# A change to a kernel

A Trainium2 kernel in raw Bass. Each change is traced through the code before it is run; then its result is given, and at the end why.

## The inputs

From the reference program:

~~~python
kernel_name = 'mk_seq_preln_d2_jaxref_r8_1abd85'
~~~

The reference program's inputs, by name, type and shape:

~~~text
L0_attn_z: float32 [2, 1024, 128]
L0_attn_wq: float32 [128, 64]
L0_attn_wk: float32 [128, 64]
L0_attn_wv: float32 [128, 64]
L0_attn_fcq_w: float32 [64, 1024]
L0_attn_fcq_b: float32 [1024]
L0_attn_fck_w: float32 [64, 1024]
L0_attn_fck_b: float32 [1024]
L0_attn_fcv_w: float32 [64, 1024]
L0_attn_fcv_b: float32 [1024]
L0_attn_fco_w: float32 [1024, 128]
L0_attn_fco_b: float32 [128]
L0_ffn_router_w: float32 [8, 128]
L0_ffn_up_proj: float32 [8, 128, 256]
L0_ffn_down_proj: float32 [8, 128, 128]
L1_attn_W_kv_down: float32 [128, 128]
L1_attn_W_k_up: float32 [128, 128]
L1_attn_W_v_up: float32 [128, 128]
L1_attn_W_q: float32 [128, 128]
L1_attn_W_q_rope: float32 [128, 32]
L1_attn_W_k_rope: float32 [128, 32]
L1_attn_W_o: float32 [128, 128]
L1_ffn_Wr1: float32 [128, 32]
L1_ffn_br1: float32 [32]
L1_ffn_Wr2: float32 [32, 8]
L1_ffn_br2: float32 [8]
L1_ffn_Ws1: float32 [128, 512]
L1_ffn_bs1: float32 [512]
L1_ffn_Ws2: float32 [512, 128]
L1_ffn_bs2: float32 [128]
L1_ffn_We1: float32 [8, 128, 512]
L1_ffn_be1: float32 [8, 512]
L1_ffn_We2: float32 [8, 512, 128]
L1_ffn_be2: float32 [8, 128]
~~~

## The kernel

This version passes the check below. Parts that the changes do not touch are left out, as marked.

~~~python
import numpy as np
from contextlib import ExitStack
import concourse.bass as bass
from concourse import mybir
F32 = mybir.dt.float32
F32R = mybir.dt.float32r
U32 = mybir.dt.uint32
ACT = mybir.ActivationFunctionType
ALU = mybir.AluOpType
AX = mybir.AxisListType
ds, ts = bass.ds, bass.ts
P = 128
E = 128
B, T = 2, 1024
N = B * T
NT = N // P
TT = T // P
BLK = 512
NBLK = N // BLK
TPB = BLK // P
EPS = 1e-5
NEXP, TOPK = 8, 2
H0, D0 = 16, 64
PAIRS = H0 // 2
STEPS0 = B * PAIRS
H1, D1, DR = 16, 8, 32
QUADS = H1 // 4
STEPS1 = B * QUADS
# ... lines 29 to 36 left out
        ins = nc.vector.bn_stats(m.stats[:, t, :], m.x[:, t, :])
# ... lines 38 to 40 left out
        ins = nc.vector.bn_aggr(m.mv[:, t, :], m.stats[:, t, :])
# ... lines 42 to 48 left out
def normalise_block(nc, v, m, j, xn_ready, transposed):
    if j >= 2:
        v.wait_ge(transposed, j - 1)
    for t in range(TPB):
        at = TPB * j + t
        ins = nc.vector.tensor_scalar(m.xn[:, j % 2, t, :], m.x[:, at, :], m.mv[:, at, 0:1], m.rstd[:, at:at + 1],
                                      ALU.subtract, ALU.mult)
# ... lines 56 to 61 left out
        ins = nc.tensor.transpose(tr[j % 2][:, ts(t, P)], m.xn[:, j % 2, t, :], m.ident[:, :])
# ... lines 63 to 69 left out
def l0_prologue(nc, m, d):
    with ExitStack() as ctx:
        def sb(name, shape, dt=F32):
            return ctx.enter_context(nc.sbuf_tensor(name, shape, dt))
        def pb(name, shape):
            return ctx.enter_context(nc.psum_tensor(name, shape, F32))
# ... lines 76 to 82 left out
        one = sb("one", [D0, 1])
# ... lines 84 to 96 left out
        def sem(name):
            return m.ctx.enter_context(nc.semaphore(name))
# ... lines 99 to 131 left out
        def _(v):
# ... lines 133 to 144 left out
            nc.vector.tensor_tensor(bqk[:, :], bq[:, :], bk[:, :], ALU.mult).then_inc(prod_ready, 1)
            for a in range(3):
                v.wait_ge(wc_hi, a + 1)
                lo, n = groups[a][0], len(groups[a])
                nc.vector.tensor_tensor(m.w_all[:, lo:lo + n, 1, :, :],
                                        product(a)[:, :, 0:D0].unsqueeze(2).to_broadcast([P, n, 2, D0]),
                                        m.w_all[:, lo:lo + n, 0, :, :], ALU.subtract).then_inc(wc_split, 1)
# ... lines 152 to 163 left out
        def _(pool):
            nc.gpsimd.memset(m.eps[:, :], EPS).then_inc(set_up, 1)
            nc.gpsimd.memset(one[:, :], 1.0).then_inc(set_up, 1)
            nc.gpsimd.memset(shift_w[:, :].bitcast(F32), 0.0).then_inc(set_up, 1)
        @block.scalar
        def _(act):
            act.wait_ge(set_up, 1)
            deviation(nc, act, m)
            def copy_xt(j):
# ... lines 173 to 175 left out
                nc.scalar.copy(xt[j % 2][:, :], tr[j % 2][:, :]).then_inc(xt_ready, 1)
            copy_xt(0)
            for a in range(3):
                act.wait_ge(wc_filled, a + 1)
                lo, n = groups[a][0], len(groups[a])
                if a == 0:
                    act.wait_ge(set_up, 3)
                nc.scalar.copy(shift_w[:, lo:lo + n], product(a)[:, :, D0]).then_inc(wc_split, 1)
                nc.scalar.copy(m.w_all[:, lo:lo + n, 0, :, :],
                               product(a)[:, :, 0:D0].unsqueeze(2).to_broadcast([P, n, 2, D0])).then_inc(wc_hi, 1)
            for j in range(NBLK):
# ... lines 187 to 190 left out
                nc.scalar.copy(m.aq[:, cols], lat[0][:, :]).then_inc(hi_done, 1)
                act.wait_ge(lat_filled, 2 * j + 2)
                nc.scalar.copy(m.kb[D0:P, cols], lat[1][D0:P, :]).then_inc(hi_done, 1)
                nc.scalar.copy(m.ak[0:D0, cols], lat[1][0:D0, :]).then_inc(hi_done, 1)
                act.wait_ge(vlat_filled, j + 1)
                nc.scalar.copy(m.c_all[:, ds(TPB * j, TPB), :], vlat[:, :, 0:D0]).then_inc(vlat_read, 1)
# ... lines 197 to 202 left out
        def _(pe):
# ... lines 204 to 233 left out
            nc.tensor.matmul(vlat[0:H0, 1, 0:1], bqk[:, :], one[:, :], start=True, stop=True).then_inc(tail_filled, 1)
# ... lines 235 to 242 left out
            for h in range(H0):
                lo = D0 * (h % 2)
# ... lines 245 to 265 left out
    for kt in range(TT):
# ... lines 267 to 274 left out
FIRST_UNITS = step_units(True, False)
# ... lines 276 to 283 left out
RING = 3
def ring_of_pairs():
    tiles = [("UNIT", u) for u in range(len(in_psum(FIRST_UNITS)))]
# ... lines 287 to 289 left out
                tiles.append(("ST", 2 * TT * n + 2 * rest[0] + rest[1]))
            elif what == "UNIT" and rest[0] not in "rn":
                tiles.append(("UNIT", place(n, tuple(rest))))
    last = first_of(STEPS0)
    return tiles + [("UNIT", last), ("UNIT", last + 1)]
LAST_UNITS = [("l", 0), ("r", 0), ("n", 0), ("g", 0)]
def l0_attention(nc, m, d):
    with ExitStack() as ctx:
        def sb(name, shape, dt=F32):
            return ctx.enter_context(nc.sbuf_tensor(name, shape, dt))
        def sem(name):
            return m.ctx.enter_context(nc.semaphore(name))
        R2 = range(2)
        qq = [[sb(f"qq{a}{h}", [P, T], F32R) for h in R2] for a in R2]
        q2 = [[sb(f"q2_{a}{h}", [P, T], F32R) for h in R2] for a in R2]
        prob = [sb(f"prob{s}", [P, 2, T]) for s in range(4)]
# ... lines 306 to 318 left out
        pair = [ctx.enter_context(nc.psum_tensor(f"pair{i}", [P, 2, BLK], F32)) for i in range(RING)]
        tiles = ring_of_pairs()
        turn = {tile: i for i, tile in enumerate(tiles)}
        def buffer(kind, at):
            return pair[turn[(kind, at)] % RING]
        def await_buffer(pe, kind, at):
            i = turn[(kind, at)]
            if i >= RING:
                before, count = tiles[i - RING]
                pe.wait_ge(exp_done if before == "ST" else read, count + 1)
# ... lines 329 to 332 left out
        st_filled, exp_done, pv_done, ut_ready = sem("st_filled"), sem("exp_done"), sem("pv_done"), sem("ut_ready")
        summed, norm_done = sem("summed"), sem("norm_done")
        block = ctx.enter_context(nc.Block())
        def batch(k):
            return T * (k // PAIRS)
        @block.sync
        def _(sp):
# ... lines 340 to 344 left out
            def rows(k, u):
                sp.wait_ge(read, u + 1)
                for h in R2:
                    sp.dma_start(q2[k % 2][h][0:1, :].bitcast(F32), mrow[TT * h:TT * (h + 1), :].bitcast(F32)
                                 ).then_inc(row_loaded, 16)
                    head = 2 * (k % PAIRS) + h
                    sp.dma_start(q2[k % 2][h][1:2, :].bitcast(F32), d["shift"][k // PAIRS, head:head + 1, :]
                                 ).then_inc(row_loaded, 16)
            def sums(k, u):
# ... lines 354 to 358 left out
                sp.dma_start(d["sums"].rearrange("a (p f) -> (a p) f", f=2 * T // P), inv_c[:, :]).then_inc(sums_moved, 16)
# ... lines 360 to 378 left out
        def _(pool):
# ... lines 380 to 389 left out
            for n in range(STEPS0):
                total = psum_k[n % 2]
                for kt in range(1, TT):
                    for h in R2:
                        pool.wait_ge(exp_done, 2 * TT * n + 2 * kt + 1 + 1)
                        if kt == 1:
                            if h == 0 and n >= 2:
                                pool.wait_ge(filled, place(n - 1, ("l", 0)) + 1)
                            nc.gpsimd.tensor_tensor(total[:, h, :], prob[0][:, h, :], prob[1][:, h, :],
                                                    ALU.add).then_inc(summed, 1)
                        else:
                            pool.wait_ge(summed, per * n + 2 * (kt - 2) + h + 1)
                            nc.gpsimd.tensor_tensor(total[:, h, :], total[:, h, :], prob[kt % 4][:, h, :],
                                                    ALU.add).then_inc(summed, 1)
        @block.scalar
        def _(act):
            def project(k, j, u):
                act.wait_ge(filled, u + 1)
                for h in R2:
                    head = 2 * (k % PAIRS) + h
                    nc.scalar.activation(qq[k % 2][h][:, ts(j, BLK)], buffer("UNIT", u)[:, h, :], ACT.Identity,
                                         bias=m.q_bias[:, head:head + 1]).then_inc(hi_done, 1)
            def keep_product(s, j):
# ... lines 413 to 415 left out
                nc.scalar.copy(ut[:, ts(j, BLK)], pv[:, ts(j, BLK)]).then_inc(ut_ready, 1)
# ... lines 417 to 419 left out
            for n in range(STEPS0):
                for what, *rest in step_script(n):
# ... lines 422 to 428 left out
                    else:
                        kt, j = rest
                        at = 2 * TT * n + 2 * kt + j
                        act.wait_ge(st_filled, at + 1)
# ... lines 433 to 438 left out
                        nc.scalar.activation(prob[kt % 4][:, :, ts(j, BLK)], buffer("ST", at)[:, :, :], ACT.Exp,
                                             scale=D0 ** -0.5).then_inc(exp_done, 1)
# ... lines 441 to 443 left out
        def _(v):
            def unit(kind, x, u, k):
                buf = buffer("UNIT", u)
                if kind == "q":
                    cols = ts(x, BLK)
                    for h in R2:
                        head = 2 * (k % PAIRS) + h
# ... lines 451 to 455 left out
                elif kind == "s":
                    v.wait_ge(filled, u + 1)
                    nc.vector.reduce_max(mx[:, x % 2, :, x // 2], buf[:, :, :], AX.X).then_inc(read, 1)
# ... lines 459 to 462 left out
                elif kind == "m":
                    v.wait_ge(row_loaded, 80 * k + 16)
                    v.wait_ge(filled, u + 1)
                    nc.vector.scalar_tensor_tensor(mrow[:, :], buf[0:2 * TT, 0, 0:P], -1.0, tcol[:, :],
                                                   ALU.mult, ALU.subtract).then_inc(read, 1)
                elif kind == "l":
                    v.wait_ge(filled, u + 1)
                    nc.vector.tensor_copy(rsum[:, :], buf[:, 0, :]).then_inc(read, 1)
# ... lines 471 to 473 left out
                elif kind == "n":
                    v.wait_ge(sums_moved, 64 * (k + 1))
                    v.wait_ge(ut_ready, 2 * (k + 1))
                    nc.vector.tensor_tensor(on[:, :], ut[:, :], rb[:, :], ALU.mult).then_inc(norm_done, 1)
# ... lines 478 to 493 left out
        def _(pe):
            def unit(kind, x, u, k):
                buf = buffer("UNIT", u)
                await_buffer(pe, "UNIT", u)
                if kind == "q":
                    cols = ds(batch(k) + BLK * x, BLK)
                    for h in R2:
                        head = 2 * (k % PAIRS) + h
# ... lines 502 to 505 left out
                elif kind == "s":
                    t, half = x // 2, x % 2
                    if half == 0 and t % TPB == 0:
                        pe.wait_ge(hi_done, 4 * k + 2 * (t // TPB) + 2)
# ... lines 510 to 529 left out
            def product(s, kt, j):
                pe.wait_ge(exp_done, 2 * TT * s + 2 * kt + j + 1)
# ... lines 532 to 541 left out
            for n in range(STEPS0):
                for what, *rest in step_script(n):
# ... lines 544 to 550 left out
                    else:
# ... lines 552 to 555 left out
                        at = 2 * TT * n + 2 * kt + j
                        await_buffer(pe, "ST", at)
                        for h in R2:
                            buf = buffer("ST", at)[:, h, :]
# ... lines 560 to 562 left out
                        ins.then_inc(st_filled, 1)
# ... lines 564 to 568 left out
def residual_out(nc, m, d):
    with ExitStack() as ctx:
        ob = ctx.enter_context(nc.sbuf_tensor("ob", [P, BLK], F32))
        tr = ctx.enter_context(nc.psum_tensor("trr", [P, TPB, P], F32))
        def sem(name):
            return m.ctx.enter_context(nc.semaphore(name))
# ... lines 575 to 593 left out
        def _(v):
            for j in range(NBLK):
                v.wait_ge(transposed, j + 1)
                xs = m.x[:, TPB * j:TPB * (j + 1), :]
                nc.vector.tensor_tensor(xs, tr[:, :, :], xs, ALU.add).then_inc(added, 1)
# ... lines 599 to 612 left out
        for at in range(0, size, width):
# ... lines 614 to 619 left out
def router(nc, m, d, layer, w_dram, w1_dram, b1_dram, b2_dram):
    L = str(layer)
    with ExitStack() as ctx:
        def sb(name, shape, dt=F32):
            return ctx.enter_context(nc.sbuf_tensor(name + "_r" + L, shape, dt))
        def sem(name):
            return m.ctx.enter_context(nc.semaphore(name + "_r" + L))
# ... lines 627 to 646 left out
        step, shifted, exp_done, gate_ready = sem("step"), sem("shifted"), sem("exp_done"), sem("gate_ready")
# ... lines 648 to 656 left out
        def _(sp):
            sp.dma_start(wr[:, :], w_dram).then_inc(loaded, 16)
            sp.dma_start(iota[:, :], d["iota"]).then_inc(loaded, 16)
            if layer == 1:
                for dst, src in ((wr1, w1_dram), (br1, b1_dram), (br2, b2_dram)):
                    sp.dma_start(dst[:, :], src).then_inc(loaded, 16)
            for (whole, _, _), (src, _, _) in zip(m.split, sources):
                sp.dma_start(whole[:, :, :], src).then_inc(experts_loaded, 16)
# ... lines 665 to 682 left out
        def _(v):
            count = [0]
            def link(ins):
                count[0] += 1
                ins.then_inc(step, 1)
                v.wait_ge(step, count[0])
# ... lines 689 to 707 left out
            v.wait_ge(exp_done, 1)
# ... lines 709 to 724 left out
            else:
                nc.vector.tensor_tensor(col[:, 3, :], top[:, :, 1], top[:, :, 0], ALU.subtract).then_inc(shifted, 1)
                v.wait_ge(exp_done, 2)
# ... lines 728 to 737 left out
            nc.vector.tensor_tensor(gate[:, :, :], gate[:, :, :], oh[:, :, :], ALU.add).then_inc(gate_ready, 1)
# ... lines 739 to 743 left out
        def _(act):
            def split_lead(start, end):
                for whole, lead, _ in chunks[start:end]:
                    nc.scalar.copy(lead, whole).then_inc(w_lead, 1)
# ... lines 748 to 750 left out
            for j in range(NBLK):
                act.wait_ge(transposed, j + 1)
                nc.scalar.copy(m.xt_all[:, ts(j, BLK)], tr[j % 2][:, :]).then_inc(xt_ready, 1)
# ... lines 754 to 760 left out
            nc.scalar.activation(ex[:, :, :], lg[:, :, :], ACT.Exp).then_inc(exp_done, 1)
            if layer == 1:
                act.wait_ge(shifted, 2)
                nc.scalar.activation(col[:, 7, :], col[:, 3, :], ACT.Exp, scale=1.0 / TOPK).then_inc(exp_done, 1)
            split_lead(first_chunks, len(chunks))
        @block.tensor
        def _(pe):
            pe.wait_ge(loaded, 16 * n_loads)
            transpose_block(nc, pe, m, 0, tr, xn_ready, xt_ready, transposed)
            for j in range(NBLK):
# ... lines 771 to 779 left out
                src = m.xt_all if layer == 0 else hr
# ... lines 781 to 788 left out
def experts0(nc, m, d):
    with ExitStack() as ctx:
        def sb(name, shape, dt=F32):
            return ctx.enter_context(nc.sbuf_tensor(name, shape, dt))
        def pb(name, shape):
            return ctx.enter_context(nc.psum_tensor(name, shape, F32))
        def sem(name):
            return m.ctx.enter_context(nc.semaphore(name))
# ... lines 797 to 800 left out
        rest = [sb(f"hid0_rest{i}", [P, BLK], F32R) for i in range(R)]
# ... lines 802 to 814 left out
        def _(pe):
            with pe.Fori(0, NBLK) as j:
# ... lines 817 to 822 left out
                for e in range(NEXP):
                    if e >= 2:
                        pe.wait_ge(hid_done, NEXP * j + e - 1)
                    for half, h in ((0, h1), (1, h2)):
                        part = ts(half, P)
# ... lines 828 to 840 left out
        def _(act):
            with act.Fori(0, NBLK) as j:
                def leading(e):
# ... lines 844 to 846 left out
                    nc.scalar.copy(lead[e % R][:, :], hid[e % R][:, :]).then_inc(lead_done, 1)
# ... lines 848 to 856 left out
                nc.scalar.copy(ob[:, :], out[:, :]).then_inc(ob_ready, 1)
# ... lines 858 to 865 left out
        def _(v):
            with v.Fori(0, NBLK) as j:
                v.wait_ge(m.spread, 16 * (j + 1))
                for e in range(NEXP):
                    at = NEXP * j + e
                    v.wait_ge(up_done, at + 1)
                    if e >= R:
                        v.wait_ge(rest_done, at - R + 1)
                    nc.vector.tensor_tensor(hid[e % R][:, :], h2[e % 2][:, :], m.gb[:, j % 2, e, :], ALU.mult
                                            ).then_inc(gated, 1)
                    v.wait_ge(gated, at + 1)
                    v.wait_ge(silu_done, at + 1)
# ... lines 878 to 881 left out
                nc.vector.tensor_tensor(xs, tr[:, :, :], xs, ALU.add).then_inc(added, 1)
def l1_prologue(nc, m, d):
    with ExitStack() as ctx:
        def sb(name, shape, dt=F32):
            return ctx.enter_context(nc.sbuf_tensor(name, shape, dt))
        def pb(name, shape):
            return ctx.enter_context(nc.psum_tensor(name, shape, F32))
        def sem(name):
            return m.ctx.enter_context(nc.semaphore(name))
# ... lines 891 to 896 left out
        ca, cb, rot, low = ([sb(f"{n}{i}", [P, BLK]) for i in range(2)] for n in ("ca", "cb", "rot", "low"))
        hi = [sb(f"hi1_{i}", [P, BLK], F32R) for i in range(2)]
# ... lines 899 to 911 left out
        def _(sp):
            for dst, src in ((wkv, d["wkv"]), (wv, d["wv1"]), (m.coef, d["coef"])):
                sp.dma_start(dst[:, :], src).then_inc(loaded, 16)
            for dst, src in ((wrope, d["wrope"]), (cs, d["cs"]), (masks, d["masks"]), (m.wk_all, d["wk1"]), (m.wq_all, d["wq1"])):
                sp.dma_start(dst[:, :, :], src).then_inc(loaded, 16)
# ... lines 917 to 924 left out
        def _(v):
            layernorm_statistics(nc, v, m)
            def rotate(u):
# ... lines 928 to 931 left out
                nc.vector.tensor_tensor(ca[u % 2][:, :], rp[u % 2][0][:, :], cs[:, 0, pos], ALU.mult)
                nc.vector.tensor_tensor(cb[u % 2][:, :], rp[u % 2][1][:, :], cs[:, 1, pos], ALU.mult).then_inc(r_read, 1)
                v.wait_ge(r_read, u + 1)
                nc.vector.tensor_tensor(rot[u % 2][:, :], ca[u % 2][:, :], cb[u % 2][:, :], ALU.add
                                        ).then_inc(rot_step, 1)
            def pack(u):
                v.wait_ge(hi_ready, u + 1)
                _, dst, n = rotary[u % 2]
                nc.vector.scalar_tensor_tensor(dst[:, ts(u // 2, BLK)], hi[u % 2][:, :].bitcast(F32),
                                               m.coef[:, 3 + 2 * n:4 + 2 * n], low[u % 2][:, :], ALU.mult, ALU.add
# ... lines 942 to 946 left out
            nc.vector.tensor_copy(m.identr[:, :], m.ident[:, :])
            nc.vector.tensor_copy(m.maskr[:, :, :], masks[:, :, :]).then_inc(m_ready, 1)
            for j in range(NBLK):
# ... lines 950 to 955 left out
                for t in range(TPB):
                    ins = nc.vector.tensor_copy(m.v_all[:, j // 2, :, TPB * (j % 2) + t, :, 0:D1],
                                                vp[:, t, :].rearrange("p (q g d) -> p q g d", q=QUADS, d=D1))
# ... lines 959 to 963 left out
        def _(act):
            deviation(nc, act, m)
            def copy_xt(j):
                act.wait_ge(transposed, j + 1)
                nc.scalar.copy(m.xt_all[:, ts(j, BLK)], tr[j % 2][:, :]).then_inc(xt_ready, 1)
            copy_xt(0)
            act.wait_ge(loaded, 16 * 8)
            for j in range(NBLK):
# ... lines 972 to 974 left out
                nc.scalar.copy(m.ck_all[:, ts(j, BLK)], ckp[:, :]).then_inc(ck_ready, 1)
                for u in (2 * j, 2 * j + 1):
# ... lines 977 to 980 left out
                    nc.scalar.activation(low[u % 2][:, :], rot[u % 2][:, :], ACT.Copy, scale=m.coef[:, c:c + 1])
                    nc.scalar.copy(hi[u % 2][:, :], rot[u % 2][:, :]).then_inc(hi_ready, 1)
        @block.tensor
        def _(pe):
            transpose_block(nc, pe, m, 0, tr, xn_ready, xt_ready, transposed)
            pe.wait_ge(loaded, 16 * 8)
            for j in range(NBLK):
                if j + 1 < NBLK:
                    transpose_block(nc, pe, m, j + 1, tr, xn_ready, xt_ready, transposed)
                pe.wait_ge(xt_ready, j + 1)
                if j:
                    pe.wait_ge(ck_ready, j)
                nc.tensor.matmul(ckp[:, :], wkv[:, :], m.xt_all[:, ts(j, BLK)], start=True, stop=True
                                 ).then_inc(ck_filled, 1)
                for u in (2 * j, 2 * j + 1):
                    if u % 2:
                        pe.wait_ge(ck_ready, j + 1)
                        if j:
                            pe.wait_ge(v_read, j)
                        for t in range(TPB):
                            ins = nc.tensor.matmul(vp[:, t, :], m.ck_all[:, ts(TPB * j + t, P)], wv[:, :],
                                                   start=True, stop=True)
                        ins.then_inc(v_filled, 1)
                    if u >= 2:
                        pe.wait_ge(r_read, u - 1)
                    src, _, n = rotary[u % 2]
                    for s in range(2):
                        ins = nc.tensor.matmul(rp[u % 2][s][:, :], wrope[:, 2 * n + s, :], src[:, ts(j, BLK)],
                                               start=True, stop=True)
                    ins.then_inc(r_filled, 1)
def s_width(t):
    return (t + 1) * P
EARLY1 = [("e", t, pair) for t in range(TPB) for pair in range(2)]
# ... lines 1014 to 1066 stand in the diff
def l1_attention(nc, m, d):
    with ExitStack() as ctx:
        def sb(name, shape, dt=F32):
            return ctx.enter_context(nc.sbuf_tensor(name, shape, dt))
        def sem(name):
            return m.ctx.enter_context(nc.semaphore(name))
        R2, R4 = range(2), range(4)
        HEAD = 3 * DR
        ROW = HEAD + 3 * D1
        kk = [sb(f"l1_kk{a}", [P, 4, T], F32R) for a in R2]
        qq = [sb(f"l1_qq{a}", [P, 4, T], F32R) for a in R2]
# ... lines 1078 to 1110 stand in the diff
                    pe.wait_ge(halves, project_units[count])
                else:
                    pe.wait_ge(read, read_count[count])
        @block.sync
        def _(sp):
            def load_heads(k, j):
# ... lines 1117 to 1123 stand in the diff
                                     src[32 * h:32 * (h + 1), half].bitcast(F32)).then_inc(heads_loaded[j], 16)
            def load_rope(k, j):
                sp.dma_start(qq[k % 2][0:HEAD, :, ts(j, BLK)].bitcast(F32),
                             m.qr[0:HEAD, ds(batch(k) + BLK * j, BLK)].unsqueeze(1)
                             .to_broadcast([HEAD, 4, BLK]).bitcast(F32)).then_inc(rope_loaded[j], 16)
            def max_rows(k, x):
                sp.wait_ge(read, read_count[place1(k - 1, ("m", x, 0))])
                sp.dma_start(qq[k % 2][ROW:ROW + 1, 2 * x:2 * x + 2, :].bitcast(F32), mrow[x][:, :].bitcast(F32)
                             ).then_inc(row_loaded[x], 16)
            for k in R2:
                for j in R2:
                    load_rope(k, j)
                    sp.wait_ge(rope_loaded[j], 16 * (k + 1))
            for k in R2:
                for j in R2:
                    load_heads(k, j)
            for x in R2:
# ... lines 1141 to 1147 stand in the diff
                if n + 1 < STEPS1:
# ... lines 1149 to 1155 stand in the diff
            for j in R2:
                sp.wait_ge(rope_loaded[j], 16 * len(ROPE_FILLS))
                sp.wait_ge(heads_loaded[j], 128 * STEPS1)
            for x in R2:
# ... lines 1160 to 1176 stand in the diff
                    act.wait_ge(read, read_count[place1(k, ("t", 0, 0))])
# ... lines 1178 to 1201 stand in the diff
        def _(pool):
            def copy_rope(k, j):
                for g in R4:
# ... lines 1205 to 1235 stand in the diff
                if kind == "e":
                    nc.vector.reduce_max(mx[:, 2 * b:2 * b + 2, a],
                                         buf[:, :].rearrange("p (h n) -> p h n", h=2)[:, :, 0:s_width(a)], AX.X
                                         ).then_inc(read, 1)
                elif kind == "s":
                    nc.vector.reduce_max(mx[:, b, a:a + 1], buf[:, 0:s_width(a)], AX.X).then_inc(read, 1)
                elif kind == "m":
                    if n + 1:
                        v.wait_ge(row_loaded[a], 16 * (n + 1))
                    nc.vector.tensor_scalar(mrow[a][:, :], buf[0:2 * TT, 0:P], -1.0, None, ALU.mult).then_inc(read, 1)
                else:
                    k = n - 1
                    parts = buf[:, :].rearrange("p (t g c) -> p t g c", t=TT, g=4)
                    nc.vector.reciprocal(rs[:, :, :], parts[:, :, :, D1]).then_inc(rs_ready, 1)
                    v.wait_ge(rs_ready, k + 1)
                    nc.vector.tensor_tensor(m.attn[:, ds(TT * (k // QUADS), TT), k % QUADS, :, :], parts[:, :, :, 0:D1],
                                            rs[:, :, :].unsqueeze(3).to_broadcast([P, TT, 4, D1]),
                                            ALU.mult).then_inc(read, 1)
            nc.vector.memset(pv[:, :], 0.0).then_inc(pv_cleared, 1)
            for u, (kind, a, b) in enumerate(START1):
                unit(kind, a, b, u, -1)
            for n in range(STEPS1):
                for kind, a, b in units_of1(n):
                    unit(kind, a, b, place1(n, (kind, a, b)), n)
            unit("t", 0, 0, first_of1(STEPS1), STEPS1)
        @block.tensor
        def _(pe):
            def score(out, k, g, t, width):
                nc.tensor.matmul(out[:, 0:min(width, BLK)], qq[k % 2][:, g, ts(t, P)],
                                 kk[k % 2][:, g, 0:min(width, BLK)], start=True, stop=(width > BLK))
                if width > BLK:
                    nc.tensor.matmul(out[:, BLK:width], qq[k % 2][:, g, ts(t, P)], kk[k % 2][:, g, BLK:width],
                                     start=True, stop=False)
                return nc.tensor.matmul(out[:, width - P:width], m.identr[:, :], m.maskr[:, 0, :], start=False, stop=True)
            def unit(kind, a, b, u, n):
# ... lines 1271 to 1281 stand in the diff
                        pe.wait_ge(rope_loaded[0], 16 * rope_fills(k))
                        pe.wait_ge(rope_copied, 8 * rope_fills(k) - 4)
                        pe.wait_ge(heads_loaded[0], 128 * (k + 1))
                    for h in R2:
                        ins = score(buf[:, ts(h, BLK)], k, 2 * b + h, a, s_width(a))
                elif kind == "s":
                    k = n + 1
                    if a == TPB and b == 0:
                        pe.wait_ge(rope_loaded[1], 16 * rope_fills(k))
                        pe.wait_ge(rope_copied, 8 * rope_fills(k))
                        pe.wait_ge(heads_loaded[1], 128 * (k + 1))
                    ins = score(buf, k, b, a, s_width(a))
                elif kind == "m":
                    pe.wait_ge(read, read_count[place1(n, ("s", TT - 1, 2 * a + 1))])
                    ins = nc.tensor.matmul(buf[0:2 * TT, 0:P], mx[:, 2 * a:2 * a + 2, :].rearrange("p h t -> p (h t)"),
                                           m.ident[:, :], start=True, stop=True)
                else:
                    pe.wait_ge(ut_ready, n)
                    for t in range(TT):
                        ins = nc.tensor.transpose(buf[:, ts(t, P)], ut[:, ts(t, P)], m.ident[:, :])
# ... lines 1302 to 1308 stand in the diff
                        else:
                            pe.wait_ge(pv_cleared, 1)
                lo, hi_ = q_pieces(kt)[piece]
                for g in R4:
                    ins = nc.tensor.matmul(pv[32 * g:32 * g + 2 * D1, lo:hi_],
                                           m.v_all[:, k // QUADS, k % QUADS, kt, g, :], prob[kt % 2][:, g, lo:hi_],
                                           start=(kt == 0), stop=(kt == TT - 1 or (kt == 3 and lo < BLK)))
                if piece == len(q_pieces(kt)) - 1:
                    ins.then_inc(pv_done, 1)
            for u, (kind, a, b) in enumerate(START1):
                unit(kind, a, b, u, -1)
            for n in range(STEPS1):
                for what, *rest in script1(n):
                    if what == "UNIT":
                        unit(*rest, place1(n, tuple(rest)), n)
                    elif what == "PV":
# ... lines 1325 to 1342 stand in the diff
def l1_output(nc, m, d):
    with ExitStack() as ctx:
        wo = ctx.enter_context(nc.sbuf_tensor("wo", [P, E], F32))
        at = [ctx.enter_context(nc.sbuf_tensor(f"at{i}", [P, BLK], F32)) for i in range(2)]
        tr = [ctx.enter_context(nc.psum_tensor(f"tr_o{i}", [P, BLK], F32)) for i in range(2)]
        out = [ctx.enter_context(nc.psum_tensor(f"out_o{i}", [P, TPB, E], F32)) for i in range(2)]
        def sem(name):
            return m.ctx.enter_context(nc.semaphore(name))
        loaded, transposed, at_ready, out_filled, added = (sem("wo_loaded"), sem("tr_o"), sem("at_ready"),
                                                           sem("out_filled"), sem("added_o"))
        block = ctx.enter_context(nc.Block())
        @block.sync
        def _(sp):
            sp.dma_start(wo[:, :], d["wo"]).then_inc(loaded, 16)
        @block.tensor
        def _(pe):
            pe.wait_ge(loaded, 16)
            for j in range(NBLK):
                if j >= 2:
                    pe.wait_ge(at_ready, j - 1)
                for t in range(TPB):
                    src = m.attn[:, TPB * j + t, :, :, :].rearrange("p a b c -> p (a b c)")
                    ins = nc.tensor.transpose(tr[j % 2][:, ts(t, P)], src, m.ident[:, :])
                ins.then_inc(transposed, 1)
                pe.wait_ge(at_ready, j + 1)
                if j >= 2:
                    pe.wait_ge(added, j - 1)
                for t in range(TPB):
                    ins = nc.tensor.matmul(out[j % 2][:, t, :], at[j % 2][:, ts(t, P)], wo[:, :], start=True, stop=True)
                ins.then_inc(out_filled, 1)
        @block.scalar
        def _(act):
            for j in range(NBLK):
# ... lines 1376 to 1378 left out
                nc.scalar.copy(at[j % 2][:, :], tr[j % 2][:, :]).then_inc(at_ready, 1)
        @block.vector
        def _(v):
            for j in range(NBLK):
                v.wait_ge(out_filled, j + 1)
                xs = m.x[:, TPB * j:TPB * (j + 1), :]
                nc.vector.tensor_tensor(xs, out[j % 2][:, :, :], xs, ALU.add).then_inc(added, 1)
def experts1(nc, m, d):
    with ExitStack() as ctx:
        def sb(name, shape, dt=F32):
            return ctx.enter_context(nc.sbuf_tensor(name, shape, dt))
        def pb(name, shape):
            return ctx.enter_context(nc.psum_tensor(name, shape, F32))
        def sem(name):
            return m.ctx.enter_context(nc.semaphore(name))
# ... lines 1394 to 1397 left out
        rest = [sb(f"silu1_rest{i}", [P, BLK], F32R) for i in range(R)]
# ... lines 1399 to 1401 left out
        tr = pb("tr_e1", [P, TPB, P])
# ... lines 1403 to 1413 left out
        def _(pe):
            with pe.Fori(0, NBLK) as j:
                cols = ds(BLK * j, BLK)
# ... lines 1417 to 1435 left out
        def _(act):
            with act.Fori(0, NBLK) as j:
                def leading(u):
# ... lines 1439 to 1444 left out
                    nc.scalar.copy(lead[u % R][:, :], s[u % R][:, :]).then_inc(lead_done, 1)
# ... lines 1446 to 1455 left out
                nc.scalar.copy(ob[:, :], out[:, :]).then_inc(ob_ready, 1)
# ... lines 1457 to 1462 left out
        def _(v):
            with v.Fori(0, NBLK) as j:
                v.wait_ge(m.spread, 16 * (j + 1))
                for u in range(NEXP * CH):
                    v.wait_ge(silu_done, UNITS * j + u + 1)
                    nc.vector.tensor_tensor(s[u % R][:, :], s[u % R][:, :], m.gb[:, j % 2, u // CH, :],
                                            ALU.mult).then_inc(gated, 1)
# ... lines 1470 to 1475 left out
                nc.vector.tensor_tensor(xs, tr[:, :, :], xs, ALU.add).then_inc(added, 1)
        @block.sync
        def _(sp):
            spread_later_gates(sp, m, d["gates1"], added)
            with sp.Fori(0, NBLK) as j:
                sp.wait_ge(added, j + 1)
                sp.dma_start(d["out"][ds(BLK * j, BLK), :].rearrange("(t p) e -> p t e", p=P),
                             m.x[:, ds(TPB * j, TPB), :]).then_inc(stored, 16)
            sp.wait_ge(stored, 16 * NBLK)
def build(nc, d):
    with ExitStack() as ctx:
        m = Mem()
        m.ctx = ctx
        def sb(name, shape, dt=F32):
            return ctx.enter_context(nc.sbuf_tensor(name, shape, dt))
# ... lines 1491 to 1493 left out
        with ExitStack() as layer:
            def sl(name, shape, dt=F32):
                return layer.enter_context(nc.sbuf_tensor(name, shape, dt))
# ... lines 1497 to 1508 left out
        with ExitStack() as layer:
            def sl(name, shape, dt=F32):
                return layer.enter_context(nc.sbuf_tensor(name, shape, dt))
# ... lines 1512 to 1521 left out
        with ExitStack() as layer:
            def sl(name, shape, dt=F32):
                return layer.enter_context(nc.sbuf_tensor(name, shape, dt))
# ... lines 1525 to 1538 left out
        with ExitStack() as layer:
            def sl(name, shape, dt=F32):
                return layer.enter_context(nc.sbuf_tensor(name, shape, dt))
# ... lines 1542 to 1551 left out
            def load_biases(sp):
                for dst, src in ((m.b1, d["b1"]), (m.b2, d["b2"])):
                    sp.dma_start(dst[:, :], src).then_inc(loaded, 16)
# ... lines 1555 to 1588 left out
        for at, rest in ((2, row // 32 == 1), (4, row // 32 == 2),
                         (6, row % 32 // 8 == 1), (8, row % 32 // 8 == 2)):
# ... lines 1591 to 1637 left out
    ins, feed = {}, {}
# ... lines 1639 to 1641 left out
        ins[name] = nc.dram_tensor("in_" + name, a.shape, _mybir.dt.float32, kind="ExternalInput").ap()
# ... lines 1643 to 1650 left out
~~~

## The check

Each version is built for the chip and then run in the instruction-level simulator with its race detector on. The run must end, and the outputs must be finite and agree with the reference within bounds. A version can fail by a data race, a semaphore race, a deadlock, NaN or inf, wrong values, a read of memory that it has not written, or a refusal by the build. The simulator fills memory that was never written with NaN and refuses most reads of bytes that still belong to an earlier tile.

## Change 1, to the kernel above

~~~diff
--- before.py
+++ after.py
@@ -1014,53 +1014,69 @@
 def late_of(pair):
     return [("s", t, 2 * pair + h) for h in range(2) for t in range(TPB, TT)] + [("m", pair, 0)]
 def units1(k_next, k_project, k_done):
-    left = [[("k", 0, 0)] * k_project, [("q", 0, 0)] * k_project, [("t", 0, 0)] * k_done]
-    out = []
-    for i, unit in enumerate(EARLY1 * k_next or left[2]):
-        out.append(unit)
-        if k_next and i in (1, 3, 5):
-            out += left[(i - 1) // 2]
-    if k_next:
-        out += late_of(0) + late_of(1)
-    return out
-START1 = [("k", 0, 0), ("q", 0, 0), ("k", 1, 0), ("q", 1, 0)] + units1(True, False, False)
+    project = [(kind, j, 0) for j in range(2) for kind in "kq"]
+    early = EARLY1 * k_next
+    return (early[:3] + project[:2] * k_project + early[3:5] + [("t", 0, 0)] * k_done + early[5:7]
+            + project[2:] * k_project + early[7:] + (late_of(0) + late_of(1)) * k_next)
+FIRST_PROJECTIONS = [(kind, j, k) for k in range(2) for j in range(2) for kind in "kq"]
+START1 = FIRST_PROJECTIONS + units1(True, False, False)
 def units_of1(n):
     return units1(n + 1 < STEPS1, n + 2 < STEPS1, n > 0)
-AT_TILE = [6, 6, 5, 5, 4, 3, 0, 0]
 def q_pieces(kt):
     lo = P * kt
     return [(lo, BLK), (BLK, T)] if lo < BLK else [(lo, T)]
+def parts1(n):
+    out = []
+    for kt in range(TT):
+        values = [("PV", kt - 1, x) for x in range(len(q_pieces(kt - 1)))] if kt else [("PV", -1, 0)] * (n > 0)
+        for g in range(4):
+            out += [("ST", kt, g, x) for x in range(len(q_pieces(kt)))]
+            if g % 2 and values:
+                out.append(values.pop(0))
+    return out
+def weight(item):
+    what, *rest = item
+    if what == "ST":
+        lo, hi = q_pieces(rest[0])[rest[2]]
+        return 160 + hi - lo
+    return {"e": 160 + 2 * P * (rest[0] + 1), "s": 160 + P * (rest[0] + 1), "k": 700, "q": 700, "t": 600, "m": 300,
+            "PV": 0}[what]
+DONE_BY = 0.86
 def script1(n):
-    left, out = units_of1(n), []
-    for kt in range(TT):
-        parts = [("ST", kt, g) for g in range(4)]
-        if kt:
-            parts += [("PV", kt - 1, x) for x in range(len(q_pieces(kt - 1)))]
-        elif n:
-            parts.append(("PV", -1, 0))
-        for x, part in enumerate(parts):
-            out.append(part)
-            for _ in range(AT_TILE[kt] * (x + 1) // len(parts) - AT_TILE[kt] * x // len(parts)):
-                if left and (kt or n + 1 < STEPS1):
-                    out.append(("UNIT",) + left.pop(0))
-    return out + [("UNIT",) + u for u in left]
+    parts, units = parts1(n), units_of1(n)
+    all_parts, all_units = sum(map(weight, parts)), sum(map(weight, units))
+    out, ahead, taken = [], 0, 0
+    for part in parts:
+        out.append(part)
+        ahead += weight(part)
+        while units and taken * DONE_BY * all_parts <= ahead * all_units and (out[-1][0] != "UNIT" or n + 1 < STEPS1):
+            taken += weight(units[0])
+            out.append(("UNIT",) + units.pop(0))
+    return out + [("UNIT",) + u for u in units]
 def first_of1(n):
     return len(START1) + sum(len(units_of1(s)) for s in range(n))
 def place1(n, unit):
     if n < 0:
         return START1.index(unit)
     return first_of1(n) + units_of1(n).index(unit)
-def ring_of_pairs1():
-    tiles = [("UNIT", u) for u in range(len(START1))]
+def piece_at(n, kt, g, x):
+    sizes = [len(q_pieces(k)) for k in range(TT)]
+    return 4 * (n * sum(sizes) + sum(sizes[:kt])) + g * sizes[kt] + x
+def pieces_before(n, kt):
+    return piece_at(n, kt, 0, 0) if kt < TT else piece_at(n + 1, 0, 0, 0)
+def rings1():
+    banks, pairs = [], []
+    for u, unit in enumerate(START1):
+        (banks if unit[0] in "kq" else pairs).append(("UNIT", u))
     for n in range(STEPS1):
         for what, *rest in script1(n):
             if what == "ST":
-                tiles.append(("ST", 4 * (TT * n + rest[0]) + rest[1]))
+                banks.append(("ST", piece_at(n, *rest)))
             elif what == "UNIT":
-                tiles.append(("UNIT", place1(n, tuple(rest))))
-    return tiles + [("UNIT", first_of1(STEPS1))]
-def projected_by(k, kind):
-    return place1(-1, (kind, k, 0)) if k < 2 else place1(k - 2, (kind, 0, 0))
+                (banks if rest[0] in "kq" else pairs).append(("UNIT", place1(n, tuple(rest))))
+    return banks, pairs + [("UNIT", first_of1(STEPS1))]
+def projected_by(k, kind, j):
+    return place1(-1, (kind, j, k)) if k < 2 else place1(k - 2, (kind, j, 0))
 ROPE_FILLS = [k for k in range(STEPS1) if k % QUADS < 2]
 def rope_fills(k):
     return len([f for f in ROPE_FILLS if f <= k])
@@ -1078,33 +1094,37 @@
         prob = [sb(f"l1_prob{s}", [P, 4, T]) for s in R2]
         low = [sb(f"l1_low{i}", [P, BLK]) for i in R2]
         hi = [sb(f"l1_hi{i}", [P, BLK], F32R) for i in R2]
+        signed = sb("l1_signed", [P, BLK])
         head = [sb(f"l1_head{s}", [P, T], F32R) for s in R2]
         ut = sb("l1_ut", [P, T])
         mx = sb("l1_mx", [P, 4, TT])
         mrow = [sb(f"l1_mrow{pair}", [2 * TT, P], F32R) for pair in R2]
         rs = sb("l1_rs", [P, TT, 4])
         pv = ctx.enter_context(nc.psum_tensor("l1_pv", [P, T], F32))
-        pair = [ctx.enter_context(nc.psum_tensor(f"l1_pair{i}", [P, T], F32)) for i in range(RING)]
-        tiles = ring_of_pairs1()
-        turn = {tile: i for i, tile in enumerate(tiles)}
-        project_units = {projected_by(k, kind): 4 * k + 2 * (kind == "q") + 2 for k in range(STEPS1) for kind in "kq"}
+        bank = [ctx.enter_context(nc.psum_tensor(f"l1_bank{i}", [P, BLK], F32)) for i in R2]
+        pair = [ctx.enter_context(nc.psum_tensor(f"l1_pair{i}", [P, T], F32)) for i in R2]
+        rings = rings1()
+        turn = {tile: (ring, i) for ring, tiles in enumerate(rings) for i, tile in enumerate(tiles)}
+        project_units = {projected_by(k, kind, j): 4 * k + 2 * j + (kind == "q") + 1
+                         for k in range(STEPS1) for kind in "kq" for j in R2}
         evict_units = [u for u in range(first_of1(STEPS1) + 1) if u not in project_units]
         read_count = {u: i + 1 for i, u in enumerate(evict_units)}
         cleared, rope_copied, pv_cleared = sem("cleared1"), sem("rope_copied"), sem("pv_cleared1")
         rope_loaded, heads_loaded = ([sem(f"{name}_loaded1{j}") for j in R2] for name in ("rope", "heads"))
         row_loaded = [sem(f"row_loaded1{x}") for x in R2]
         filled, read, halves, headed = sem("work_filled1"), sem("work_read1"), sem("halves"), sem("headed")
-        rs_ready = sem("rs_ready")
+        rs_ready, signed_done = sem("rs_ready"), sem("signed_done")
         st_filled, exp_done, pv_done, ut_ready = sem("st_filled1"), sem("exp_done1"), sem("pv_done1"), sem("ut_ready1")
         block = ctx.enter_context(nc.Block())
         def batch(k):
             return T * (k // QUADS)
         def buffer(kind, at):
-            return pair[turn[(kind, at)] % RING]
+            ring, i = turn[(kind, at)]
+            return (bank, pair)[ring][i % 2]
         def await_buffer(pe, kind, at):
-            i = turn[(kind, at)]
-            if i >= RING:
-                before, count = tiles[i - RING]
+            ring, i = turn[(kind, at)]
+            if i >= 2:
+                before, count = rings[ring][i - 2]
                 if before == "ST":
                     pe.wait_ge(exp_done, count + 1)
                 elif count in project_units:
@@ -1117,7 +1137,7 @@
                 half = ts(j, BLK)
                 if k:
                     sp.wait_ge(heads_loaded[j], 128 * k)
-                sp.wait_ge(headed, 4 * k + 2 + j + 1)
+                sp.wait_ge(headed, 4 * k + 2 * j + 2)
                 for dst, src in ((kk, head[0]), (qq, head[1])):
                     for h in R4:
                         sp.dma_start(dst[k % 2][HEAD:P, h, half].bitcast(F32),
@@ -1141,7 +1161,7 @@
                 max_rows(0, x)
             for n in range(STEPS1):
                 if n + 2 < STEPS1:
-                    sp.wait_ge(st_filled, 4 * (TT * n + TPB))
+                    sp.wait_ge(st_filled, pieces_before(n, TPB))
                     if n + 2 in ROPE_FILLS:
                         load_rope(n + 2, 0)
                     load_heads(n + 2, 0)
@@ -1149,7 +1169,7 @@
                     for x in R2:
                         max_rows(n + 1, x)
                 if n + 2 < STEPS1:
-                    sp.wait_ge(st_filled, 4 * TT * (n + 1))
+                    sp.wait_ge(st_filled, pieces_before(n, TT))
                     if n + 2 in ROPE_FILLS:
                         load_rope(n + 2, 1)
                     load_heads(n + 2, 1)
@@ -1160,17 +1180,15 @@
                 sp.wait_ge(row_loaded[x], 16 * STEPS1)
         @block.scalar
         def _(act):
-            def project(k, kind, u):
+            def project(k, kind, j, u):
                 act.wait_ge(filled, u + 1)
-                c = 6 + 2 * (kind == "q")
+                c, v = 6 + 2 * (kind == "q"), 4 * k + 2 * j + (kind == "q")
                 one = m.coef[:, 10:11] if kind == "k" else m.coef[:, 11:12]
-                for j in R2:
-                    v = 4 * k + 2 * (kind == "q") + j
-                    if v >= 2:
-                        act.wait_ge(headed, v - 1)
-                    src = buffer("UNIT", u)[:, ts(j, BLK)]
-                    nc.scalar.activation(low[v % 2][:, :], src, ACT.Identity, scale=m.coef[:, c:c + 1], bias=one)
-                    nc.scalar.copy(hi[v % 2][:, :], src).then_inc(halves, 1)
+                if v >= 2:
+                    act.wait_ge(headed, v - 1)
+                src = buffer("UNIT", u)[:, :]
+                nc.scalar.activation(low[v % 2][:, :], src, ACT.Identity, scale=m.coef[:, c:c + 1], bias=one)
+                nc.scalar.copy(hi[v % 2][:, :], src).then_inc(halves, 1)
             def keep_product(k):
                 act.wait_ge(pv_done, TT * (k + 1))
                 if k:
@@ -1178,24 +1196,24 @@
                 nc.scalar.copy(ut[:, :], pv[:, :]).then_inc(ut_ready, 1)
             for g in R4:
                 nc.scalar.copy(kk[0][0:HEAD, g, 0:BLK], m.kr[0:HEAD, 0:BLK].bitcast(F32)).then_inc(rope_copied, 1)
-            for u, (kind, x, _) in enumerate(START1):
-                if kind in "kq":
-                    project(x, kind, u)
+            for u, (kind, j, k) in enumerate(FIRST_PROJECTIONS):
+                project(k, kind, j, u)
             for n in range(STEPS1):
                 for what, *rest in script1(n):
                     if what == "UNIT":
                         if rest[0] in "kq":
-                            project(n + 2, rest[0], place1(n, tuple(rest)))
+                            project(n + 2, rest[0], rest[1], place1(n, tuple(rest)))
                     elif what == "PV":
                         if rest[0] < 0:
                             keep_product(n - 1)
                     else:
-                        kt, g = rest
-                        at = 4 * (TT * n + kt) + g
+                        kt, g, x = rest
+                        at = piece_at(n, *rest)
+                        lo, end = q_pieces(kt)[x]
                         act.wait_ge(st_filled, at + 1)
                         if TT * n + kt >= 2:
                             act.wait_ge(pv_done, TT * n + kt - 1)
-                        nc.scalar.activation(prob[kt % 2][:, g, P * kt:T], buffer("ST", at)[:, P * kt:T], ACT.Exp,
+                        nc.scalar.activation(prob[kt % 2][:, g, lo:end], buffer("ST", at)[:, 0:end - lo], ACT.Exp,
                                              scale=SCALE1).then_inc(exp_done, 1)
             keep_product(STEPS1 - 1)
         @block.gpsimd
@@ -1205,31 +1223,39 @@
                     nc.gpsimd.tensor_copy(kk[k % 2][0:HEAD, g, ts(j, BLK)],
                                           m.kr[0:HEAD, ds(batch(k) + BLK * j, BLK)].bitcast(F32)
                                           ).then_inc(rope_copied, 1)
+            def put_head(k, kind, j):
+                c, at = 6 + 2 * (kind == "q"), 4 * k + 2 * j + (kind == "q")
+                pool.wait_ge(halves, at + 1)
+                if k:
+                    pool.wait_ge(heads_loaded[j], 128 * k)
+                if at:
+                    pool.wait_ge(headed, at)
+                nc.gpsimd.tensor_scalar(signed[:, :], hi[at % 2][:, :].bitcast(F32), m.coef[:, c + 1:c + 2], None,
+                                        ALU.mult).then_inc(signed_done, 1)
+                pool.wait_ge(signed_done, at + 1)
+                nc.gpsimd.tensor_tensor(head[kind == "q"][:, ts(j, BLK)], signed[:, :], low[at % 2][:, :], ALU.add
+                                        ).then_inc(headed, 1)
             pool.wait_ge(rope_copied, 4)
             copy_rope(0, 1)
+            for kind, j, k in FIRST_PROJECTIONS[:4]:
+                put_head(k, kind, j)
             copy_rope(1, 0)
             copy_rope(1, 1)
+            for kind, j, k in FIRST_PROJECTIONS[4:]:
+                put_head(k, kind, j)
             for n in range(STEPS1):
+                for kind, j, _ in units_of1(n):
+                    if kind in "kq":
+                        put_head(n + 2, kind, j)
                 if n + 2 in ROPE_FILLS:
-                    pool.wait_ge(st_filled, 4 * (TT * n + TPB))
+                    pool.wait_ge(st_filled, pieces_before(n, TPB))
                     copy_rope(n + 2, 0)
-                    pool.wait_ge(st_filled, 4 * TT * (n + 1))
+                    pool.wait_ge(st_filled, pieces_before(n, TT))
                     copy_rope(n + 2, 1)
         @block.vector
         def _(v):
-            def put_head(k, kind):
-                c = 6 + 2 * (kind == "q")
-                for j in R2:
-                    at = 4 * k + 2 * (kind == "q") + j
-                    v.wait_ge(halves, at + 1)
-                    if k:
-                        v.wait_ge(heads_loaded[j], 128 * k)
-                    nc.vector.scalar_tensor_tensor(head[kind == "q"][:, ts(j, BLK)], hi[at % 2][:, :].bitcast(F32),
-                                                   m.coef[:, c + 1:c + 2], low[at % 2][:, :], ALU.mult, ALU.add
-                                                   ).then_inc(headed, 1)
             def unit(kind, a, b, u, n):
                 if kind in "kq":
-                    put_head(a if n < 0 else n + 2, kind)
                     return
                 buf = buffer("UNIT", u)
                 v.wait_ge(filled, u + 1)
@@ -1271,11 +1297,10 @@
                 buf = buffer("UNIT", u)
                 await_buffer(pe, "UNIT", u)
                 if kind in "kq":
-                    k = a if n < 0 else n + 2
+                    k = b if n < 0 else n + 2
                     w, src = (m.wk_all, m.ck_all) if kind == "k" else (m.wq_all, m.xt_all)
-                    for j in R2:
-                        ins = nc.tensor.matmul(buf[:, ts(j, BLK)], w[:, k % QUADS, :], src[:, ds(batch(k) + BLK * j, BLK)],
-                                               start=True, stop=True)
+                    ins = nc.tensor.matmul(buf[:, :], w[:, k % QUADS, :], src[:, ds(batch(k) + BLK * a, BLK)],
+                                           start=True, stop=True)
                 elif kind == "e":
                     k = n + 1
                     if a == 0 and b == 0:
@@ -1302,7 +1327,7 @@
                 ins.then_inc(filled, 1)
             def product(k, kt, piece):
                 if piece == 0:
-                    pe.wait_ge(exp_done, 4 * (TT * k + kt + 1))
+                    pe.wait_ge(exp_done, pieces_before(k, kt + 1))
                     if kt == 0:
                         if k:
                             pe.wait_ge(ut_ready, k)
@@ -1325,18 +1350,17 @@
                         kt, piece = rest
                         product(n if kt >= 0 else n - 1, kt % TT, piece)
                     else:
-                        kt, g = rest
-                        at = 4 * (TT * n + kt) + g
+                        kt, g, x = rest
+                        at = piece_at(n, *rest)
                         if kt == 0 and g % 2 == 0:
                             pe.wait_ge(row_loaded[g // 2], 16 * (n + 1))
                         await_buffer(pe, "ST", at)
                         buf = buffer("ST", at)
-                        for x, (lo, hi_) in enumerate(q_pieces(kt)):
-                            ins = nc.tensor.matmul(buf[:, lo:hi_], kk[n % 2][:, g, ts(kt, P)], qq[n % 2][:, g, lo:hi_],
-                                                   start=True, stop=(x > 0))
-                            if x == 0:
-                                ins = nc.tensor.matmul(buf[:, lo:lo + P], m.identr[:, :], m.maskr[:, 1, :],
-                                                       start=False, stop=True)
+                        lo, end = q_pieces(kt)[x]
+                        ins = nc.tensor.matmul(buf[:, 0:end - lo], kk[n % 2][:, g, ts(kt, P)], qq[n % 2][:, g, lo:end],
+                                               start=True, stop=(x > 0))
+                        if x == 0:
+                            ins = nc.tensor.matmul(buf[:, 0:P], m.identr[:, :], m.maskr[:, 1, :], start=False, stop=True)
                         ins.then_inc(st_filled, 1)
             product(STEPS1 - 1, TT - 1, 0)
             unit("t", 0, 0, first_of1(STEPS1), STEPS1)
~~~

### Trace

1. The diff, hunk by hunk.
- `units1`, `FIRST_PROJECTIONS`, `START1`: projections become one half `j` each, and "t" moves after `early[3:5]`.
- `parts1`, `weight`, `script1`: ST is split into pieces, and units are placed by weight instead of by `AT_TILE`.
- `piece_at`, `pieces_before`, `rings1`, `projected_by`: two rings replace one.
- Allocation: `signed` [P,512] in SBUF; PSUM `bank` x2 and `pair` x2; semaphore `signed_done`; new `project_units`.
- Sync: new thresholds on `headed` and `st_filled`.
- Scalar: `project` takes one half; Exp works per piece.
- GpSimd: `put_head` moves here from Vector as two instructions through `signed`.
- PE: one matmul per projection, new `exp_done` thresholds, ST per piece into `buf[:, 0:end-lo]`.

2. PSUM. `pv` is 4 KiB (2 banks), `bank` is 2 x 1 bank, and `pair` is 2 x 2 banks. The sum is 8 banks of 8. ST pieces are at most 512 columns: kt=0 gives (0,512),(512,1024), and kt=4 gives (512,1024). "e" writes `ts(h, BLK)` in a two-bank pair. Everything fits. `signed` adds 2 KiB of SBUF per partition; the total cannot be formed.

3. Piece numbering. Sizes are 2,2,2,2,1,1,1,1, sum 12, so 48 pieces per step. `parts1` emits kt, then g, then x. piece_at(0,0,0,0)=0, (0,0,0,1)=1, (0,0,1,0)=2, (0,4,0,0)=32, (1,0,0,0)=48. These rise by one in script order, so `st_filled >= at + 1` and `exp_done >= count + 1` name the right piece. pieces_before(n,TPB)=48n+32 covers every ST that touches columns 0:512, and this closes the sync and Pool thresholds.

4. Projection numbering. v = 4k+2j+(q). FIRST_PROJECTIONS gives 0..7; step n gives 4(n+2)..+3 in the order k0,q0,k1,q1. `project_units` is v+1, matching `halves`, which is incremented once per projection. Scalar reuses `low[v%2]` after `headed >= v-1`, meaning the head of v-2 is done. Pool reads after `halves >= at+1`.

5. `signed` on Pool: is it overwritten while it is read? `pool.wait_ge(headed, at)` comes before the write, and `pool.wait_ge(signed_done, at + 1)` before the read. Both operands are in SBUF, so the rule that GpSimd cannot reach PSUM is kept. The `head` columns wait for `heads_loaded[j] >= 128k`, and sync loads after `headed >= 4k+2j+2`, which is q of that half, with k of that half earlier on Pool and waited for through `headed`. Ordered.

6. Startup on Pool and PE. Pool does copy_rope(0,1), four heads, copy_rope(1,*), four heads. PE issues eight projections, the third waiting for `halves >= 1`. Scalar's v=2 waits for `headed >= 1`, which Pool gives once `rope_copied >= 4` and `halves >= 1`. Sync load_heads(0,0) needs headed 2. No cycle appears here.

7. Where does "t" stand against ("PV",-1,0)? This matters, because PE's "t" does `pe.wait_ge(ut_ready, n)`. The n-th increment of `ut_ready` comes from `keep_product(n-1)`, which first does `act.wait_ge(pv_done, TT * (k + 1))`, that is 8n. The 8n-th `pv_done` comes from `product(n-1, 7, 0)`, issued by PE at ("PV",-1,0) of script n. So "t" has to follow that item in PE's order. In `parts1`, the item follows ST(0,0,0), ST(0,0,1), ST(0,1,0), ST(0,1,1), four items of weight 672: ahead=2688 there.

8. Middle trip, n=1..5. Parts weigh 4*(1344+1216+1088+960+672+544+416+288)=26112. Units weigh e 6400, projections 2800, t 600, s 15872, m 600: 26272. Ahead of t: 416+416+672+1400+672+928=4504. The test `taken * DONE_BY * all_parts <= ahead * all_units` needs ahead >= about 3850, more than 2688. So "t" lands after PV(-1).

9. n=6: no projections. Ahead of t is 3104, units total 23472, and the need is about 2970, still above 2688. "t" falls after the next ST (3360). This trip holds, narrowly.

10. Last trip, n=7. STEPS1 = 2*4 = 8. units_of1(7)=units1(False, False, True): `early` is empty, no projections, no late units, leaving [("t",0,0)]. script1(7) appends ST(0,0,0), ahead=672, taken=0. The while test reads 0 <= 672*600, true. The second clause, `out[-1][0] != "UNIT" or n + 1 < STEPS1`, sees out[-1][0]="ST", hence true. So the script begins ST(0,0,0), UNIT t, ST(0,0,1), ST(0,1,0), ST(0,1,1), PV(-1). The removed code had `if left and (kt or n + 1 < STEPS1)`, which kept "t" out of kt=0 in the last step. Nothing in the new clause does so.

11. Values at that point. PE reaches "t" with n=7 and waits for `ut_ready >= 7`. Increments so far: keep_product(0..5), made in scripts 1..6, give 6. keep_product(6) is at Scalar's ("PV",-1) in script 7 and wants pv_done 56. Script 6 issued PV(-1) (value 48) and kt 0..6 of step 6, giving 55. The 56th is in product(6,7,0), behind PE's blocked "t". Scalar meanwhile stands at ST(0,0,1), on a `st_filled` that PE has not issued. Could another engine supply it? `ut_ready` is incremented only in `keep_product`, on Scalar. Could the PE queue pass the wait? The Trainium skill says only LDWEIGHTS is pulled ahead and matmuls stay in program order, so the product cannot overtake. The cycle is closed.

12. Remaining places. Ring releases: a bank reused after a projection waits on `halves`; a pair waits on `read`, whose count excludes projections and matches Vector's order, since Vector returns for "kq". prob reuse: `pv_done >= 8n+kt-1` stays before each Exp piece. `product` waits for pieces_before(k, kt+1), covering all four g. The mask matmul follows piece 0 in the same bank with start=False, on columns 0:P, the diagonal. None of these fails earlier.

13. Weighing. Steps 3 to 6 and 12 show ordered accesses. The cycle of steps 10 and 11 depends on no timing: it lies in the static order of script1(7). SBUF space is the one open point, with 2 KiB of growth. The forecast is that the run stops in the last attention step of layer 1, with PE waiting for `ut_ready` and Scalar for `st_filled`.

Verdict before the run: it deadlocks (chance of passing: 3 in 100).

### Result

The version deadlocked.

~~~text
DeadlockException: Deadlock detected!
simulate(): machine quiescent with 25 timeline(s) still parked — deadlock:
  core 0 I-12245: parked on SemWait { wait: SyncWait { sync_type: semaphore, id: 205, ant_name: Some("ut_ready1"), wait_mode: sem_ge_imm, wait_value: Some(7), wait_reg: None }, receive_overhead_ns: 29 }
  core 0 I-12465: parked on SemWait { wait: SyncWait { sync_type: semaphore, id: 97, ant_name: Some("barrier_Pool_Activation_PE_DVE_SP_release"), wait_mode: sem_ge_imm, wait_value: Some(1), wait_reg: None }, receive_overhead_ns: 0 }
  core 0 I-12467: parked on SemWait { wait: SyncWait { sync_type: semaphore, id: 96, ant_name: Some("barrier_Pool_Activation_PE_DVE_SP_gather"), wait_mode: sem_ge_imm, wait_value: Some(4), wait_reg: None }, receive_overhead_ns: 8 }
[cut]
~~~

## Trying a fix

Steps 10 and 11 found it: `ut_ready1` with `wait_value: Some(7)` is PE's wait before the last step's "t". A repair must keep "t" behind `("PV", -1, 0)`; `script1` sets that order for every engine, so the guard belongs there. The message is cut after the barrier waits.

~~~diff
--- before.py
+++ after.py
@@ -1050,5 +1050,6 @@
         out.append(part)
         ahead += weight(part)
-        while units and taken * DONE_BY * all_parts <= ahead * all_units and (out[-1][0] != "UNIT" or n + 1 < STEPS1):
+        while (units and taken * DONE_BY * all_parts <= ahead * all_units
+               and (units[0][0] != "t" or ("PV", -1, 0) in out)):
             taken += weight(units[0])
             out.append(("UNIT",) + units.pop(0))
~~~

In step 7 "t" now follows PV(-1), so PE issues the 56th `pv_done` before waiting for `ut_ready >= 7`. Scalar needs four earlier ST pieces, already issued. Steps 1 to 6 keep their order, since "t" already came later; step 0 has no "t". The dropped clause could matter only in step 7, and with its one unit it had no effect there either. No space or counts change. The remaining risk is a race or wrong values in the tail that the deadlock hid. Chance of passing: 90 in 100.

The patched version passed the check.

The run confirms that placing "t" behind `("PV", -1, 0)` ends the deadlock and that the tail behind it passes; the patched version was not run on a chip. The patch cures the fault and gives up no part of the change. "for every engine" is false: only PE and Scalar walk `script1`; Vector and Pool walk `units_of1`. Putting back the removed test on `kt` would also serve, untested.

## Why change 1 failed

The deciding rule comes from the code: "t" of step n must follow the product that completes step n-1 in PE's order. Before the change, `if left and (kt or n + 1 < STEPS1)` held it out of kt = 0 in the last step.

A chip would likely hang too (not run): the wait value cannot be reached, and the Trainium skill's TensorE page pulls only LDWEIGHTS ahead, keeping matmuls in program order.

The trace in hindsight. The forecast was right, and steps 10 and 11 decided it. Recounted, the weights 26112, 26272, 4504, 23472 and 3104 and the thresholds near 3850 and 2970 against 2688 all hold, so steps 8 and 9 rightly clear n = 1 to 6. The SBUF doubt left open in step 2 is settled by the patched version, which keeps the same allocations and passes. The orderings closed in steps 3 to 6 and 12 fit that pass in the simulator. The runs showed no second fault.

To carry over. When a weighted or proportional placement replaces a fixed table in a static schedule, run it by hand for the last step, where the list of units is short, and check that each unit still follows the item on the same in-order queue that its wait depends on.
